# Perceiver cross-attention, eight linear-attention layers and a sparse expert feed-forward

A Trainium2 kernel in Tile, and a series of changes to it. Each change is traced through the code, then its result is given.

The kernel first runs cross-attention from 512 latents to 8704 keys, cut into 68 chunks of 128 that four head pairs take in units with a running maximum and running sums. A step list built in Python interleaves `score`, projections, `maxima`, `exponentials`, `weigh` and `sums`, and nc.tensor follows that list in code order while the other engines may be reordered. Keys and values live in `kvp`, copied scores in `sp`, and the eight PSUM banks are split over `ps_s`, `ps_j`, `ps_m` and `ps_o`. Eight layers of elementwise linear attention and a gelu network follow, with weights streamed through the pool `big`. A controller then picks one token per group for each expert, and the expert outputs are scattered back and added to the residual.

## The inputs

The reference program's inputs, by name, type and shape:

~~~text
x: float32 [1, 512, 512]
ctx_1024: float32 [1, 8192, 512]
L0_xattn_gamma_x: float32 [512]
L0_xattn_beta_x: float32 [512]
L0_xattn_gamma_l: float32 [512]
L0_xattn_beta_l: float32 [512]
L0_xattn_Wq: float32 [512, 512]
L0_xattn_Wkv: float32 [512, 1024]
L0_xattn_Wo: float32 [512, 512]
L0_attn_Wq: float32 [8, 512, 512]
L0_attn_bq: float32 [8, 512]
L0_attn_Wk: float32 [8, 512, 512]
L0_attn_bk: float32 [8, 512]
L0_attn_Wv: float32 [8, 512, 512]
L0_attn_bv: float32 [8, 512]
L0_attn_Wo: float32 [8, 512, 512]
L0_attn_bo: float32 [8, 512]
L0_attn_ln1_s: float32 [8, 512]
L0_attn_ln1_b: float32 [8, 512]
L0_attn_Wf1: float32 [8, 512, 2048]
L0_attn_bf1: float32 [8, 2048]
L0_attn_Wf2: float32 [8, 2048, 512]
L0_attn_bf2: float32 [8, 512]
L0_attn_ln2_s: float32 [8, 512]
L0_attn_ln2_b: float32 [8, 512]
L0_ffn_controller: float32 [512, 16, 4]
L0_ffn_f1: float32 [512, 16, 4, 64]
L0_ffn_f2: float32 [16, 4, 64, 512]
L0_ffn_bias: float32 [16, 4, 64]
~~~

## The kernel

This version passes the check below.

~~~python
from contextlib import ExitStack
import concourse.bass as bass
import concourse.tile as tile
from concourse import mybir
from concourse._compat import with_exitstack
from concourse.masks import make_identity
F32 = mybir.dt.float32
I32 = mybir.dt.int32
AF = mybir.ActivationFunctionType
ALU = mybir.AluOpType
AX = mybir.AxisListType
PSUM = bass.MemoryType.PSUM
DRAM = bass.MemoryType.DRAM
P = 128
D = 512
DC = D // P
T = 512
TT = T // P
CTX = 8192
BLK = 512
NBLK = CTX // BLK
SPT = 4
NT = NBLK // SPT
NCHUNK = (CTX + T) // P
HD = 64
NPAIR = 4
NL = 8
DFF = 2048
NF = DFF // P
GS = 16
NG = T // GS
NES = 64
SCALE = HD**-0.5
C_GX, C_BX, C_GL, C_BL = 0, 4, 8, 12
C_BQ, C_BK, C_BV = 16, 48, 80
C_BF1 = 112
C_EB = C_BF1 + NL * NF
NCOL = C_EB + NES // 2
R_BO, R_S1, R_B1, R_BF2, R_S2, R_B2 = range(6)
K_MASK, K_GM, K_TIE, K_PICK = 0, 512, 520, 536
NSQ = NES * (P // GS) // P
NC = K_PICK
NK = NC + NSQ * P
@with_exitstack
def perceiver_kernel(
    ctx: ExitStack, tc: tile.TileContext, x, cx, wq_x, wkv_x, wo_x, wq, wk, wv, wo, wf1, wf2,
    ctrl, f1, f2, cols, rows, consts, trig, out,
):
    nc = tc.nc
    def pool(name, bufs, space=None, stack=ctx, **kw):
        if space is not None:
            kw["space"] = space
        return stack.enter_context(tc.tile_pool(name=name, bufs=bufs, **kw))
    cpool = pool("const", 1)
    res = pool("res", 1)
    small = pool("small", 4)
    BIGW = DC * 512
    def big_tile(p, name):
        return p.tile([P, BIGW], F32, tag="big", name=name)
    ident = cpool.tile([P, P], F32, name="ident")
    make_identity(nc, ident)
    x_sb = res.tile([P, TT, D], F32, name="x_sb")
    col = cpool.tile([P, NCOL], F32, name="col")
    nc.sync.dma_start(out=col, in_=cols)
    def rsqrt_of(var, n, eps):
        ve = small.tile([P, n], F32, tag=f"ve{n}", name="ve")
        nc.vector.tensor_scalar(ve, var, eps, None, ALU.add)
        yi = small.tile([P, n], I32, tag=f"yi{n}", name="yi")
        nc.vector.tensor_scalar(yi, ve.bitcast(I32), 1, None, ALU.logical_shift_right)
        vh = small.tile([P, n], F32, tag=f"vh{n}", name="vh")
        nc.vector.tensor_scalar(vh, ve, -0.5, None, ALU.mult)
        yg = small.tile([P, n], I32, tag=f"yg{n}", name="yg")
        nc.vector.tensor_scalar(yg, yi, -1.0, float(0x5F3759DF), ALU.mult, ALU.add)
        y = yg.bitcast(F32)
        for _ in range(3):
            t = small.tile([P, n], F32, tag=f"nt{n}", name="nt")
            if n == 1:
                nc.vector.scalar_tensor_tensor(t, y, y, vh, ALU.mult, ALU.mult)
            else:
                nc.vector.tensor_tensor(t, y, y, ALU.mult)
                nc.vector.tensor_tensor(t, t, vh, ALU.mult)
            y2 = small.tile([P, n], F32, tag=f"ny{n}", name="ny")
            nc.vector.scalar_tensor_tensor(y2, t, 1.5, y, ALU.add, ALU.mult)
            y = y2
        return y
    def moments(src, n):
        mv = small.tile([P, n, 2], F32, tag=f"mv{n}", name="mv")
        for i in range(n):
            st = small.tile([P, 6], F32, tag="st", name="st")
            nc.vector.bn_stats(st, src[:, i, :])
            nc.vector.bn_aggr(mv[:, i, :], st)
        return mv
    def normalize(dst, src, n, eps):
        mv = moments(src, n)
        r = rsqrt_of(mv[:, :, 1], n, eps)
        for i in range(n):
            nc.vector.tensor_scalar(
                dst[:, i, :], src[:, i, :], mv[:, i, 0:1], r[:, i : i + 1], ALU.subtract, ALU.mult
            )
    def weights(p, src, name):
        w = big_tile(p, name)[:, : DC * 512].rearrange("p (c f) -> p c f", c=DC)
        nc.sync.dma_start(out=w, in_=src.rearrange("(c p) f -> p c f", p=P))
        return w
    xa = ExitStack()
    xpool = pool("xattn", 1, stack=xa)
    cbp = pool("x_rows", 4, stack=xa)
    xnp = pool("x_feat", 4, stack=xa)
    kvp = pool("x_kv", 27, stack=xa)
    sp = pool("x_s", 18, stack=xa)
    tmp = pool("x_tmp", 1, stack=xa)
    ps_s = pool("ps_s", 3, PSUM, stack=xa)
    ps_j = pool("ps_j", 2, PSUM, stack=xa)
    ps_m = pool("ps_m", 1, PSUM, stack=xa)
    ps_o = pool("ps_o", 1, PSUM, stack=xa)
    xa.enter_context(tc.manual_schedule(engines={nc.tensor.engine}))
    def rows_tile(name):
        return cbp.tile([P, D], F32, tag="rows", name=name)
    def kv_tile(name):
        return kvp.tile([P, BLK], F32, tag="kv", name=name)
    def bank(name, shape=None):
        return ps_j.tile(shape or [P, BLK], F32, tag="j", name=name)
    def load_rows(tiles, src):
        for t, dst in enumerate(tiles):
            nc.sync.dma_start(out=dst, in_=src[t * P : (t + 1) * P, :])
    mvs, roots = {}, {}
    def moments_of(b, t):
        if t == 0:
            mvs[b] = small.tile([P, TT, 2], F32, tag="mvx", name="mvx")
        st = small.tile([P, 6], F32, tag="st", name="st")
        nc.vector.bn_stats(st, rows_of[b][t])
        nc.vector.bn_aggr(mvs[b][:, t, :], st)
    def roots_of(b):
        roots[b] = rsqrt_of(mvs[b][:, :, 1], TT, 1e-5)
    def centre(b, t):
        src = rows_of[b][t]
        nc.vector.tensor_scalar(
            src, src, mvs[b][:, t, 0:1], roots[b][:, t : t + 1], ALU.subtract, ALU.mult
        )
    def normalizing(b):
        yield from ((moments_of, b, t) for t in range(TT))
        yield (roots_of, b)
        yield from ((centre, b, t) for t in range(TT))
    wkv = xpool.tile([P, 2, DC, D], F32, tag="wkv", name="wkv")
    ones = cpool.tile([P, HD], F32, name="ones")
    nc.gpsimd.memset(ones, 1.0)
    qT = xpool.tile([P, NPAIR, T], F32, tag="qT", name="qT")
    oT = [xpool.tile([P, 2, T], F32, tag=f"oT{p}", name=f"oT{p}") for p in range(2)]
    oT += [x_sb[:, 2 * i : 2 * i + 2, :] for i in range(2)]
    H2 = HD // 2
    k_sb, v_sb, xT, part, rows_of, trigs = {}, {}, {}, {}, {}, {}
    def transpose_rows(b, dc, gcol, bcol):
        tiles = rows_of[b]
        pt = bank("pt")
        for t in range(TT):
            nc.tensor.transpose(pt[:, t * P : (t + 1) * P], tiles[t][:, dc * P : (dc + 1) * P], ident)
        xT[b, dc] = xnp.tile([P, BLK], F32, tag="xn", name="xn")
        nc.scalar.activation(
            xT[b, dc], pt, AF.Identity,
            bias=col[:, bcol + dc : bcol + dc + 1], scale=col[:, gcol + dc : gcol + dc + 1],
        )
    def keys_of(b, j):
        pk = bank("pk")
        for dc in range(DC):
            nc.tensor.matmul(
                pk, wkv[:, 0, dc, j * P : (j + 1) * P], xT[b, dc], start=(dc == 0), stop=(dc == DC - 1)
            )
        half = j % 2
        if half == 0:
            for c in ("cos0", "sin0", "sin1", "cos1"):
                part[c] = tmp.tile([P, BLK], F32, tag=c, name=c)
        if b == 0:
            nc.scalar.copy(part["cos" + str(half)], pk)
        else:
            for i, c in enumerate(("cos", "sin")):
                nc.vector.tensor_tensor(part[c + str(half)], pk, trigs[b][:, i, :], ALU.mult)
        if half == 0:
            return
        lo, hi = part["cos0"], part["cos1"]
        if b:
            nc.gpsimd.tensor_tensor(lo, lo, part["sin1"], ALU.subtract)
            nc.gpsimd.tensor_tensor(hi, hi, part["sin0"], ALU.add)
        for p in (j - 1, j):
            k_sb[b, p] = kv_tile(f"k{b}_{p}")
            for h in range(2):
                src = slice((p % 2 * 2 + h) * H2, (p % 2 * 2 + h + 1) * H2)
                for i, half_of in enumerate((lo, hi)):
                    o = h * HD + i * H2
                    nc.sync.dma_start(out=k_sb[b, p][o : o + H2, :], in_=half_of[src, :])
    def values_of(b, t):
        pv = bank("pv")
        for dc in range(DC):
            nc.tensor.matmul(
                pv, xT[b, dc][:, t * P : (t + 1) * P], wkv[:, 1, dc, :], start=(dc == 0), stop=(dc == DC - 1)
            )
        for p in range(NPAIR):
            if t == 0:
                v_sb[b, p] = kv_tile(f"v{b}_{p}")
            nc.scalar.copy(v_sb[b, p][:, t * P : (t + 1) * P], pv[:, p * P : (p + 1) * P])
    wo_last, x_last = [], []
    def fetch_block(b):
        rows_of[b] = [rows_tile(f"cb{t}") for t in range(TT)]
        load_rows(rows_of[b], cx[(b - 1) * BLK : b * BLK, :])
        trigs[b] = xpool.tile([P, 2, BLK], F32, tag="trig", name="tg", bufs=1)
        nc.sync.dma_start(out=trigs[b], in_=trig[:, b - 1])
    def normalize_block(b):
        for f, *a in normalizing(b):
            f(*a)
    def fetch_last():
        wo_last.extend(rows_tile(f"wo{p}") for p in range(NPAIR))
        load_rows(wo_last, wo_x)
    def fetch_weights(i):
        nc.sync.dma_start(out=wkv[:, i], in_=wkv_x[:, i * D : (i + 1) * D].rearrange("(c p) f -> p c f", p=P))
    fetch_block(1)
    fetch_weights(0)
    rows_of[0] = [kv_tile(f"lat{t}") for t in range(TT)]
    load_rows(rows_of[0], x)
    fetch_weights(1)
    wqx = [kv_tile(f"wqx{c}") for c in range(DC)]
    load_rows(wqx, wq_x)
    normalize_block(1)
    for dc in range(DC):
        transpose_rows(1, dc, C_GX, C_BX)
    for j in range(DC):
        keys_of(1, j)
    fetch_block(2)
    normalize_block(0)
    normalize_block(0)
    for t in range(TT):
        values_of(1, t)
    for dc in range(DC):
        transpose_rows(0, dc, C_GL, C_BL)
    for p in range(NPAIR):
        pk = bank("pq")
        for dc in range(DC):
            nc.tensor.matmul(
                pk, wqx[dc][:, p * P : (p + 1) * P], xT[0, dc], start=(dc == 0), stop=(dc == DC - 1)
            )
        nc.vector.tensor_scalar(qT[:, p, :], pk, SCALE, None, ALU.mult)
    for j in range(DC):
        keys_of(0, j)
        values_of(0, j)
    normalize_block(2)
    STEP = 3.5
    units, met, k = [], [0] * NPAIR, 0
    while min(met) < NCHUNK:
        p = k % NPAIR
        upto = min(NCHUNK, int(2 + STEP * k)) if k else 4
        if upto > met[p]:
            units.append((p, met[p], upto))
            met[p] = upto
        k += 1
    size = [c1 - c0 for p, c0, c1 in units]
    last_of = {p: max(u for u in range(len(units)) if units[u][0] == p) for p in range(NPAIR)}
    steps = [(u, i) for u, n in enumerate(size) for i in range(n)]
    end = [sum(size[: u + 1]) - 1 for u in range(len(units))]
    todo = {}
    def at(s, f, *a):
        todo.setdefault(s, []).append((f, a))
    need = {}
    for s, (u, i) in enumerate(steps):
        need.setdefault((units[u][1] + i) // TT, s)
    begin = 0
    for b in range(2, NBLK + 1):
        work = [(0.55, transpose_rows, b, dc, C_GX, C_BX) for dc in range(DC)]
        work.append((0.0, fetch_block, b + 1) if b < NBLK else (0.0, fetch_last))
        ahead = list(normalizing(b + 1)) if b < NBLK else []
        for f, j in zip((keys_of, keys_of, values_of, keys_of, keys_of, values_of, values_of, values_of),
                        (0, 1, 0, 2, 3, 1, 2, 3)):
            work.append((3.47, f, b, j))
            if len(work) > 7:
                work += [(0.0, *ahead.pop(0)) for _ in range(min(2, len(ahead)))]
        stop = max(begin + 1, need[b] - 1)
        total, done = sum(c[0] for c in work), 0.0
        for c, f, *a in work:
            at(begin + min(int(done / total * (stop - begin)), stop - begin - 1), f, *a)
            done += c
        begin = stop
    scores, mx, mrow, alpha, mbc, es, po = {}, {}, {}, {}, {}, {}, {}
    def score(u, i):
        p, c0, c1 = units[u]
        b, o = divmod((c0 + i) * P, BLK)
        pc = [ps_s.tile([P, T], F32, tag="s", name="pc") for h in range(2)]
        for h in range(2):
            hs = slice(h * HD, (h + 1) * HD)
            nc.tensor.matmul(pc[h], k_sb[b, p][hs, o : o + P], qT[hs, p, :], start=True, stop=True)
        sc = scores[u, i] = sp.tile([P, 2, T], F32, tag="s", name="sc")
        for h in range(2):
            nc.scalar.copy(sc[:, h, :], pc[h])
            if i == 1:
                if h == 0:
                    mx[u] = xpool.tile([P, 2, T], F32, tag="mx", name="mx")
                nc.vector.tensor_tensor(mx[u][:, h, :], pc[h], scores[u, 0][:, h, :], ALU.max)
            elif i:
                nc.vector.tensor_tensor(mx[u][:, h, :], pc[h], mx[u][:, h, :], ALU.max)
    def maxima(u):
        p = units[u][0]
        new = small.tile([P, 2 * TT], F32, tag="mrow", name="mrow", bufs=8)
        for h in range(2):
            pt = bank("pmx", [P, TT, P])
            for qc in range(TT):
                nc.tensor.transpose(pt[:, qc, :], mx[u][:, h, qc * P : (qc + 1) * P], ident)
            nc.vector.tensor_reduce(new[:, h * TT : (h + 1) * TT], pt, AX.X, ALU.max)
        if p in mrow:
            nc.vector.tensor_tensor(new, new, mrow[p], ALU.max)
            a = alpha[u] = small.tile([P, 2 * TT], F32, tag="alpha", name="alpha", bufs=4)
            nc.vector.tensor_tensor(a, mrow[p], new, ALU.subtract)
            nc.scalar.activation(a, a, AF.Exp)
        mrow[p] = new
    def maxima_rows(u):
        mbc[u] = ps_m.tile([P, 2, T], F32, tag="m", name="mbc")
        m = mrow[units[u][0]]
        for c in range(2 * TT):
            h, qc = divmod(c, TT)
            nc.tensor.transpose(
                mbc[u][:, h, qc * P : (qc + 1) * P], m[:, c : c + 1].to_broadcast([P, P]), ident
            )
    def shrink(u):
        p = units[u][0]
        pa = bank("pa")
        for qc in range(TT):
            for h in range(2):
                c = h * TT + qc
                nc.tensor.matmul(
                    pa[h * HD : (h + 1) * HD, qc * P : (qc + 1) * P],
                    alpha[u][:, c : c + 1].to_broadcast([P, HD]), ident,
                    start=True, stop=True,
                )
        nc.vector.tensor_tensor(
            oT[p], oT[p], pa.unsqueeze(1).to_broadcast([P, 2, T]), ALU.mult
        )
    def exponentials(u, i):
        sc = scores[u, i]
        nc.vector.tensor_tensor(sc, sc, mbc[u], ALU.subtract)
        nc.scalar.activation(sc, sc, AF.Exp)
        if i == 1:
            es[u] = xpool.tile([P, 2, T], F32, tag="es", name="es")
            nc.gpsimd.tensor_tensor(es[u], scores[u, 0], sc, ALU.add)
        elif i:
            nc.gpsimd.tensor_tensor(es[u], es[u], sc, ALU.add)
    def weigh(u, i):
        p, c0, c1 = units[u]
        b, t = divmod(c0 + i, TT)
        if i == 0:
            if u in alpha:
                shrink(u)
            po[u] = ps_o.tile([P, T], F32, tag="o", name="po")
        for h in range(2):
            nc.tensor.matmul(
                po[u][h * HD : (h + 1) * HD, :],
                v_sb[b, p][:, t * P + h * HD : t * P + (h + 1) * HD],
                scores[u, i][:, h, :], start=(i == 0), stop=(i == c1 - c0 - 1),
            )
        if i == c1 - c0 - 1:
            gather(oT[p][:, 0, :], po[u], u)
    outT = {}
    def gather(dst, src, u):
        if u in alpha:
            nc.vector.tensor_tensor(dst, src, dst, ALU.add)
        else:
            nc.scalar.copy(dst, src)
    def sums(u):
        p = units[u][0]
        pd = bank("pd")
        for h in range(2):
            nc.tensor.matmul(pd[h * HD : (h + 1) * HD, :], ones, es[u][:, h, :], start=True, stop=True)
        gather(oT[p][:, 1, :], pd, u)
        if u == last_of[p]:
            outT[p] = kv_tile(f"out{p}")
            nc.vector.reciprocal(oT[p][:, 1, :], oT[p][:, 1, :])
            nc.vector.tensor_tensor(outT[p], oT[p][:, 0, :], oT[p][:, 1, :], ALU.mult)
    for u, n in enumerate(size):
        at(end[u], maxima, u)
        span = size[u + 1] if u + 1 < len(size) else n
        for i in range(n):
            s = end[u] + 2 + i * span // n
            at(s, exponentials, u, i)
            at(s + 2, weigh, u, i)
        at(end[u] + 1 + span + 2, sums, u)
    rank = {exponentials: 3, maxima: 2, maxima_rows: 4, weigh: 5, sums: 6}
    for u in range(len(size)):
        at(end[u] + 1, maxima_rows, u)
    for s in range(max(todo) + 1):
        if s < len(steps):
            score(*steps[s])
        for f, a in sorted(todo.get(s, []), key=lambda e: rank.get(e[0], 1)):
            f(*a)
    x_last.extend(xnp.tile([P, D], F32, tag="xn", name="xl") for t in range(TT))
    load_rows(x_last, x)
    for t in range(TT):
        pc = bank("pc")
        for p in range(NPAIR):
            nc.tensor.matmul(
                pc, outT[p][:, t * P : (t + 1) * P], wo_last[p], start=(p == 0), stop=(p == NPAIR - 1)
            )
        nc.vector.tensor_tensor(x_sb[:, t, :], pc, x_last[t], ALU.add)
    xa.close()
    big = pool("big", 2 * NT, reuse_waits="tile")
    fc_ = pool("f_c", 1)
    w_c = fc_.tile([P, DC, NES], F32, name="w_c")
    nc.sync.dma_start(out=w_c, in_=ctrl.rearrange("(c p) e -> p c e", p=P))
    cst = fc_.tile([P, NC], F32, name="cst")
    nc.sync.dma_start(out=cst, in_=consts[:, :NC])
    pick = fc_.tile([NES, NSQ, P], F32, name="pick")
    nc.sync.dma_start(
        out=pick, in_=consts[:NES, K_PICK : K_PICK + NSQ * P].rearrange("s (q r) -> s q r", q=NSQ)
    )
    def transpose_into(dst, src, t, space, tag):
        pt = space.tile([P, DC, P], F32, tag=tag, name="pt")
        for dc in range(DC):
            nc.tensor.transpose(pt[:, dc, :], src[:, dc * P : (dc + 1) * P], ident)
        nc.scalar.copy(dst[:, :, t * P : (t + 1) * P], pt)
    with ExitStack() as s_:
        mm = pool("ps_mm", 5, PSUM, stack=s_)
        acc = pool("ps_acc", 3, PSUM, stack=s_)
        cpl = pool("s_cur", 2, stack=s_)
        rpool = pool("s_rows", 1, stack=s_)
        qkv = pool("s_qkv", 2, stack=s_)
        fea = pool("s_fea", 4, stack=s_)
        hpool = pool("s_h", NF, stack=s_)
        H = T // 2
        EARLY = 5
        ncol = rpool.tile([P, C_BV - C_BQ], F32, name="ncol")
        nc.vector.tensor_scalar(ncol, col[:, C_BQ:C_BV], -1.0, None, ALU.mult)
        def elu1(ps, c, e, accum=None):
            m = qkv.tile([P, T], F32, name="m")
            nc.scalar.activation(m, ps, AF.Relu, bias=ncol[:, c - C_BQ : c - C_BQ + 1], scale=-1.0)
            r = qkv.tile([P, T], F32, name="r")
            nc.scalar.activation(r, ps, AF.Relu, bias=col[:, c : c + 1])
            nc.scalar.activation(m, m, AF.Exp, scale=-1.0)
            nc.vector.scalar_tensor_tensor(m, m, -1.0, r, ALU.add, ALU.add)
            if accum is None:
                nc.gpsimd.tensor_scalar(e, m, 1.0, None, ALU.add)
            else:
                nc.vector.tensor_scalar(e, m, 1.0, None, ALU.add, ALU.add, accum_out=accum)
        def feature(ps, w, c0, xT, t0=0, n=T):
            for dc in range(DC):
                nc.tensor.matmul(
                    ps[:, t0 : t0 + n], w[:, dc, c0 : c0 + P], xT[:, dc, t0 : t0 + n],
                    start=(dc == 0), stop=(dc == DC - 1),
                )
        def features(chunks, xT, late, done):
            held = [(mm.tile([P, T], F32, tag="mm", name="ps"), *c) for c in chunks[:EARLY]]
            for t0 in (0, H):
                for i, (ps, w, c0) in enumerate(held):
                    feature(ps, w, c0, xT, t0, H)
                    if t0:
                        done(i, ps)
                if not t0:
                    for t, src in late:
                        transpose_into(xT, src, t, acc, "acc")
            for i, (w, c0) in enumerate(chunks[EARLY:], EARLY):
                ps = mm.tile([P, T], F32, tag="mm", name="ps")
                feature(ps, w, c0, xT)
                done(i, ps)
        def residual(ps, old, bias, mv, i, t):
            g = qkv.tile([P, D], F32, tag="g", name="g", bufs=4)
            nc.vector.tensor_tensor(g, ps, bias, ALU.add)
            nc.scalar.activation(g, g, AF.Gelu_apprx_tanh)
            nc.vector.tensor_tensor(g, g, old[:, t, :], ALU.add)
            st = small.tile([P, 6], F32, tag="st", name="st")
            nc.vector.bn_stats(st, g)
            nc.vector.bn_aggr(mv[:, i, :], st)
            return g
        def norm(g, mv, r, i, new, scale, shift, t):
            nc.vector.scalar_tensor_tensor(g, g, mv[:, i, 0:1], scale, ALU.subtract, ALU.mult)
            nc.vector.scalar_tensor_tensor(new[:, t, :], g, r[:, i : i + 1], shift, ALU.mult, ALU.add)
        cur = cpl.tile([P, TT, D], F32, tag="cur", name="cur0")
        curT = cpl.tile([P, DC, T], F32, tag="curT", name="curT0")
        normalize(cur, x_sb, TT, 1e-5)
        late = []
        for t in range(TT):
            transpose_into(curT, cur[:, t, :], t, acc, "acc")
        s_.enter_context(tc.manual_schedule(engines={nc.tensor.engine}))
        for l in range(NL):
            w_k = weights(big, wk[l], f"wk{l}")
            w_q = weights(big, wq[l], f"wq{l}")
            w_v = weights(big, wv[l], f"wv{l}")
            w_o = weights(big, wo[l], f"wo{l}")
            w_1 = [weights(big, wf1[l][:, i * 512 : (i + 1) * 512], f"w1_{l}_{i}") for i in range(4)]
            w_2 = [weights(big, wf2[l][i * 512 : (i + 1) * 512, :], f"w2_{l}_{i}") for i in range(4)]
            row = []
            for i in range(6):
                rt = rpool.tile([P, D], F32, tag="row", name=f"row{l}_{i}", bufs=9)
                nc.scalar.dma_start(out=rt, in_=rows[l, i].partition_broadcast(P))
                row.append(rt)
            kf, ksum, y, vt = {}, {}, {}, {}
            def taken(i, ps):
                ac = i % DC
                if i < DC:
                    kf[ac] = fea.tile([P, T], F32, tag="k", name="kf")
                    ksum[ac] = small.tile([P, 1], F32, tag="ksum", name="ksum")
                    elu1(ps, C_BK + l * DC + ac, kf[ac], ksum[ac])
                elif i < 2 * DC:
                    qf = fea.tile([P, T], F32, tag="q", name="qf", bufs=2)
                    elu1(ps, C_BQ + l * DC + ac, qf)
                    y[ac] = fea.tile([P, T], F32, tag="y", name="y")
                    nc.vector.tensor_scalar(y[ac], qf, ksum[ac], 1e-6, ALU.mult, ALU.add)
                    nc.vector.reciprocal(y[ac], y[ac])
                    nc.gpsimd.tensor_tensor(y[ac], qf, y[ac], ALU.mult)
                else:
                    c = C_BV + l * DC + ac
                    kvs = small.tile([P, 1], F32, tag="kvs", name="kvs")
                    nc.vector.scalar_tensor_tensor(
                        kf[ac], ps, col[:, c : c + 1], kf[ac], ALU.add, ALU.mult, accum_out=kvs
                    )
                    nc.vector.tensor_scalar(y[ac], y[ac], kvs, None, ALU.mult)
                    vt[ac] = y[ac]
            chunks = [(w, ac * P) for w in (w_k, w_q, w_v) for ac in range(DC)]
            features(chunks, curT, late, taken)
            mid = cpl.tile([P, TT, D], F32, tag="cur", name="mid")
            midT = cpl.tile([P, DC, T], F32, tag="curT", name="midT")
            for t0 in (0, 2):
                po = [acc.tile([P, D], F32, tag="acc", name=f"po_{l}_{t0 + i}") for i in range(2)]
                cuts = (0, DC - 1, DC) if t0 == 0 else (0, DC)
                for a0, a1 in zip(cuts, cuts[1:]):
                    for i in range(2):
                        ts = slice((t0 + i) * P, (t0 + i + 1) * P)
                        for ac in range(a0, a1):
                            nc.tensor.matmul(
                                po[i], vt[ac][:, ts], w_o[:, ac, :], start=(ac == 0), stop=(ac == DC - 1)
                            )
                mv = small.tile([P, 2, 2], F32, tag="mv2", name="mv")
                g = [residual(po[i], cur, row[R_BO], mv, i, t0 + i) for i in range(2)]
                r = rsqrt_of(mv[:, :, 1], 2, 1e-6)
                for i in range(2):
                    norm(g[i], mv, r, i, mid, row[R_S1], row[R_B1], t0 + i)
            for t in range(2):
                transpose_into(midT, mid[:, t, :], t, acc, "acc")
            late = [(t, mid[:, t, :]) for t in (2, 3)]
            hT = {}
            def hidden(fc, ps):
                hT[fc] = hpool.tile([P, T], F32, tag="h", name="h")
                c = C_BF1 + l * NF + fc
                nc.scalar.activation(hT[fc], ps, AF.Gelu_apprx_tanh, bias=col[:, c : c + 1])
            features([(w_1[fc // 4], (fc % 4) * P) for fc in range(NF)], midT, late, hidden)
            cur = cpl.tile([P, TT, D], F32, tag="cur", name="cur")
            curT = cpl.tile([P, DC, T], F32, tag="curT", name="curT") if l + 1 < NL else None
            for t in range(TT):
                pf = acc.tile([P, D], F32, tag="acc", name="pf")
                for fc in range(NF):
                    nc.tensor.matmul(
                        pf, hT[fc][:, t * P : (t + 1) * P], w_2[fc // 4][:, fc % 4, :],
                        start=(fc == 0), stop=(fc == NF - 1),
                    )
                mv = small.tile([P, 1, 2], F32, tag="mv1", name="mv")
                g = residual(pf, mid, row[R_BF2], mv, 0, t)
                norm(g, mv, rsqrt_of(mv[:, :, 1], 1, 1e-6), 0, cur, row[R_S2], row[R_B2], t)
                if l + 1 < NL and t and t < 3:
                    transpose_into(curT, cur[:, t - 1, :], t - 1, acc, "acc")
            late = [(t, cur[:, t, :]) for t in (2, 3)]
        for t in range(TT):
            nc.vector.tensor_tensor(x_sb[:, t, :], x_sb[:, t, :], cur[:, t, :], ALU.add)
    with ExitStack() as f_:
        mm = pool("ps_mmf", 4, PSUM, stack=f_)
        acc = pool("ps_accf", 4, PSUM, stack=f_)
        fp = pool("f", 1, stack=f_)
        ft = pool("f_t", 3, stack=f_)
        fb = pool("f_b", 10, stack=f_)
        w_f1 = [weights(big, f1[:, i * 512 : (i + 1) * 512], f"f1_{i}") for i in range(8)]
        z = big_tile(fb, "z").rearrange("p (t d) -> p t d", t=TT)
        zT = big_tile(fb, "zT").rearrange("p (c t) -> p c t", c=DC)
        perm = fp.tile([NES, T], F32, name="perm")
        selT = [big_tile(fb, f"selT{dc}").rearrange("p (e g) -> p e g", e=NES) for dc in range(DC)]
        w_f2 = [weights(fb if i < 4 else big, f2[i * 512 : (i + 1) * 512, :], f"f2_{i}") for i in range(8)]
        GT = P // GS
        for t in range(TT):
            ts = slice(t * P, (t + 1) * P)
            normalize(z[:, t : t + 1], x_sb[:, t : t + 1], 1, 1e-5)
            transpose_into(zT, z[:, t, :], t, mm, "mm")
            pl = mm.tile([NES, P], F32, tag="mm", name="pl")
            for dc in range(DC):
                nc.tensor.matmul(pl, w_c[:, dc, :], zT[:, dc, ts], start=(dc == 0), stop=(dc == DC - 1))
            lg = ft.tile([NES, GT, GS], F32, name="lg")
            nc.vector.tensor_tensor(
                lg, pl.rearrange("p (g s) -> p g s", s=GS),
                cst[:NES, K_TIE : K_TIE + GS].unsqueeze(1).to_broadcast([NES, GT, GS]), ALU.add,
            )
            gm = ft.tile([NES, GT], F32, name="gm")
            nc.vector.tensor_reduce(gm, lg, AX.X, ALU.max)
            nc.vector.tensor_tensor(
                perm[:, ts].rearrange("p (g s) -> p g s", s=GS), lg,
                gm.unsqueeze(2).to_broadcast([NES, GT, GS]), ALU.is_equal,
            )
            pp = mm.tile([P, NES], F32, tag="mm", name="pp")
            nc.tensor.transpose(pp, perm[:, ts], ident[:NES, :NES])
            bd = ft.tile([P, NES, GT], F32, name="bd")
            nc.vector.tensor_tensor(
                bd, pp.unsqueeze(2).to_broadcast([P, NES, GT]),
                cst[:, K_GM : K_GM + GT].unsqueeze(1).to_broadcast([P, NES, GT]), ALU.mult,
            )
            for dc in range(DC):
                psl = mm.tile([P, NES, GT], F32, tag="mm", name="psl")
                nc.tensor.matmul(
                    psl.rearrange("p e g -> p (e g)"), z[:, t, dc * P : (dc + 1) * P],
                    bd.rearrange("p e g -> p (e g)"), start=True, stop=True,
                )
                eng = nc.scalar.copy if dc % 2 else nc.vector.tensor_copy
                eng(selT[dc].rearrange("p e (g t) -> p e g t", t=TT)[:, :, :, t], psl)
        px = []
        for q in range(NSQ):
            pe = mm.tile([P, T], F32, tag="mm", name="pe")
            nc.tensor.matmul(pe, pick[:, q, :], perm, start=True, stop=True)
            px.append(fp.tile([P, T], F32, name=f"px{q}"))
            nc.vector.tensor_tensor(px[q], pe, cst[:, K_MASK : K_MASK + T], ALU.mult)
        NPR = NES // 2
        PB = 512 // NG
        inn = fp.tile([P, NPR, NG], F32, name="inn")
        it2 = [big_tile(fb, f"it2_{q}").rearrange("p (t d) -> p t d", t=TT) for q in range(NSQ)]
        for bk in range(NPR // PB):
            pi = mm.tile([P, PB, NG], F32, tag="mm", name="pi")
            for k in range(PB):
                for e in range(2):
                    es = 2 * (bk * PB + k) + e
                    for dc in range(DC):
                        nc.tensor.matmul(
                            pi[e * HD : (e + 1) * HD, k, :],
                            w_f1[es // 8][:, dc, (es % 8) * HD : (es % 8 + 1) * HD],
                            selT[dc][:, es, :], start=(dc == 0), stop=(dc == DC - 1),
                        )
            dst = inn[:, bk * PB : (bk + 1) * PB, :]
            bcol = col[:, C_EB + bk * PB : C_EB + (bk + 1) * PB]
            nc.vector.tensor_tensor(dst, pi, bcol.unsqueeze(2).to_broadcast([P, PB, NG]), ALU.add)
            nc.vector.tensor_scalar(dst, dst, 0.0, None, ALU.max)
        for o in range(NES // 8):
            pis = [mm.tile([P, D], F32, tag="mm", name=f"pis{e}") for e in range(2)]
            for k in range(4):
                for e in range(2):
                    hs = slice(e * HD, (e + 1) * HD)
                    nc.tensor.matmul(
                        pis[e][k * NG : (k + 1) * NG, :], inn[hs, 4 * o + k, :], w_f2[o][hs, k, :],
                        start=True, stop=True,
                    )
            for e in range(2):
                it = ft.tile([P, D], F32, name="it", bufs=6)
                (nc.scalar.copy if e else nc.vector.tensor_copy)(it, pis[e])
                j = 2 * (o % 2) + e
                for t in range(TT):
                    (nc.sync if e else nc.gpsimd).dma_start(
                        out=it2[o // 2][j * NG : (j + 1) * NG, t, :],
                        in_=it.rearrange("(r t) d -> t r d", t=TT)[t],
                    )
        po = [acc.tile([P, D], F32, tag="acc", name=f"po_f{t}") for t in range(TT)]
        for q in range(NSQ):
            for t in range(TT):
                nc.tensor.matmul(
                    po[t], px[q][:, t * P : (t + 1) * P], it2[q][:, t, :], start=(q == 0), stop=(q == NSQ - 1)
                )
        for t in range(TT):
            y = ft.tile([P, D], F32, name="y")
            nc.vector.tensor_tensor(y, po[t], x_sb[:, t, :], ALU.add)
            nc.sync.dma_start(out=out[t * P : (t + 1) * P, :], in_=y)
def _constants():
    import numpy as np
    f = np.float32
    c = np.zeros((P, NK), f)
    rows = np.arange(P)
    c[:, K_MASK : K_MASK + T] = np.arange(T)[None, :] // GS % (P // GS) == rows[:, None] % (P // GS)
    c[:, K_GM : K_GM + P // GS] = np.arange(P // GS)[None, :] == rows[:, None] // GS
    c[:, K_TIE : K_TIE + GS] = np.linspace(0.0, 1e-6, GS).astype(f)
    j, k = rows // NG, rows % NG // (P // GS)
    for q in range(NSQ):
        c[8 * (2 * q + j // 2) + j % 2 + 2 * k, K_PICK + q * P + rows] = 1.0
    inv = (f(1.0) / np.power(f(10000.0), np.arange(0, HD, 2, dtype=f) / f(HD))).astype(f)
    theta = np.arange(CTX, dtype=f)[None, :] * inv[rows % (HD // 2)][:, None]
    trig = np.stack([np.cos(theta), np.sin(theta)], 1).astype(f)
    trig = trig.reshape(P, 2, NBLK, BLK).transpose(0, 2, 1, 3)
    return c, np.ascontiguousarray(trig)
def kernel(**inputs):
    import numpy as np
    import concourse.bacc as bacc
    from concourse.bass_utils import run_bass_kernel_spmd
    a = {k: np.asarray(v) for k, v in inputs.items()}
    xa, at, ff = ({k[len(s):]: v for k, v in a.items() if k.startswith(s)} for s in ("L0_xattn_", "L0_attn_", "L0_ffn_"))
    def by_feature(v):
        return v.reshape(-1, P).T
    cols = np.concatenate(
        [by_feature(v) for v in (
            xa["gamma_x"], xa["beta_x"], xa["gamma_l"], xa["beta_l"],
            at["bq"], at["bk"], at["bv"], at["bf1"], ff["bias"],
        )], axis=1,
    )
    rows = np.stack([at[k] for k in ("bo", "ln1_s", "ln1_b", "bf2", "ln2_s", "ln2_b")], axis=1)
    consts, trig = _constants()
    halves = np.arange(D).reshape(2, 4, 2, HD // 2).transpose(0, 2, 1, 3).reshape(D)
    halves = np.concatenate([halves, D + np.arange(D)])
    send = {
        "x": a["x"].reshape(T, D), "cx": a["ctx_1024"].reshape(CTX, D),
        "wq_x": xa["Wq"], "wkv_x": xa["Wkv"][:, halves], "wo_x": xa["Wo"],
        "wq": at["Wq"], "wk": at["Wk"], "wv": at["Wv"], "wo": at["Wo"], "wf1": at["Wf1"], "wf2": at["Wf2"],
        "ctrl": ff["controller"].reshape(D, NES), "f1": ff["f1"].reshape(D, NES * HD),
        "f2": ff["f2"].reshape(NES * HD, D),
        "cols": cols, "rows": rows, "consts": consts, "trig": trig,
    }
    nc = bacc.Bacc("TRN2", target_bir_lowering=False, num_devices=1)
    arrays, args = {}, []
    for name, v in send.items():
        v = np.ascontiguousarray(v)
        arrays[f"in_{name}"] = v
        args.append(
            nc.dram_tensor(f"in_{name}", v.shape, mybir.dt.from_np(v.dtype), kind="ExternalInput").ap()
        )
    out = nc.dram_tensor("out_0", (T, D), F32, kind="ExternalOutput")
    args.append(out.ap())
    with tile.TileContext(nc) as tc:
        perceiver_kernel(tc, *args)
    r = run_bass_kernel_spmd(nc, [arrays], core_ids=[0])
    return r.results[0]["out_0"].reshape(1, T, D)
~~~

## The check

Each version is built for the chip and then run in the instruction-level simulator with its race detector on. The run must end, and the outputs must be finite and agree with the reference within bounds. A version can fail by a data race (a PSUM bank conflict among them), a semaphore race, a deadlock, NaN or inf, wrong values, a read of memory that it has not written, or a refusal by the build. The simulator fills memory that was never written with NaN and refuses most reads of bytes that still belong to an earlier tile. Tile gives a tile its slot at its first write; tiles of one tag take their slots in the order in which the code first writes them, while other ready work may be reordered; a deadlock over slots is found when the kernel is built.

## Change 1, to the kernel above

~~~diff
--- before.py
+++ after.py
@@ -37,9 +37,9 @@
 C_EB = C_BF1 + NL * NF
 NCOL = C_EB + NES // 2
 R_BO, R_S1, R_B1, R_BF2, R_S2, R_B2 = range(6)
-K_MASK, K_GM, K_TIE, K_PICK = 0, 512, 520, 536
+K_ROT, K_MASK, K_GM, K_TIE, K_PICK = 0, 128, 640, 648, 664
 NSQ = NES * (P // GS) // P
-NC = K_PICK
+NC = 664
 NK = NC + NSQ * P
 @with_exitstack
 def perceiver_kernel(
@@ -47,9 +47,8 @@
     ctrl, f1, f2, cols, rows, consts, trig, out,
 ):
     nc = tc.nc
-    def pool(name, bufs, space=None, stack=ctx, **kw):
-        if space is not None:
-            kw["space"] = space
+    def pool(name, bufs, space=None, stack=ctx):
+        kw = {} if space is None else {"space": space}
         return stack.enter_context(tc.tile_pool(name=name, bufs=bufs, **kw))
     cpool = pool("const", 1)
     res = pool("res", 1)
@@ -62,6 +61,8 @@
     x_sb = res.tile([P, TT, D], F32, name="x_sb")
     col = cpool.tile([P, NCOL], F32, name="col")
     nc.sync.dma_start(out=col, in_=cols)
+    cst = cpool.tile([P, NC], F32, name="cst")
+    nc.sync.dma_start(out=cst, in_=consts[:, :NC])
     def rsqrt_of(var, n, eps):
         ve = small.tile([P, n], F32, tag=f"ve{n}", name="ve")
         nc.vector.tensor_scalar(ve, var, eps, None, ALU.add)
@@ -105,8 +106,8 @@
     xpool = pool("xattn", 1, stack=xa)
     cbp = pool("x_rows", 4, stack=xa)
     xnp = pool("x_feat", 4, stack=xa)
-    kvp = pool("x_kv", 27, stack=xa)
-    sp = pool("x_s", 18, stack=xa)
+    kvp = pool("x_kv", 24, stack=xa)
+    sp = pool("x_s", 15, stack=xa)
     tmp = pool("x_tmp", 1, stack=xa)
     ps_s = pool("ps_s", 3, PSUM, stack=xa)
     ps_j = pool("ps_j", 2, PSUM, stack=xa)
@@ -140,7 +141,12 @@
         yield from ((moments_of, b, t) for t in range(TT))
         yield (roots_of, b)
         yield from ((centre, b, t) for t in range(TT))
-    wkv = xpool.tile([P, 2, DC, D], F32, tag="wkv", name="wkv")
+    lat = [rows_tile(f"lat{t}") for t in range(TT)]
+    load_rows(lat, x)
+    wqx = [kv_tile(f"wqx{c}") for c in range(DC)]
+    load_rows(wqx, wq_x)
+    wkv = xpool.tile([P, DC, 2 * D], F32, tag="wkv", name="wkv")
+    nc.sync.dma_start(out=wkv, in_=wkv_x.rearrange("(c p) f -> p c f", p=P))
     ones = cpool.tile([P, HD], F32, name="ones")
     nc.gpsimd.memset(ones, 1.0)
     qT = xpool.tile([P, NPAIR, T], F32, tag="qT", name="qT")
@@ -162,7 +168,7 @@
         pk = bank("pk")
         for dc in range(DC):
             nc.tensor.matmul(
-                pk, wkv[:, 0, dc, j * P : (j + 1) * P], xT[b, dc], start=(dc == 0), stop=(dc == DC - 1)
+                pk, wkv[:, dc, j * P : (j + 1) * P], xT[b, dc], start=(dc == 0), stop=(dc == DC - 1)
             )
         half = j % 2
         if half == 0:
@@ -190,7 +196,7 @@
         pv = bank("pv")
         for dc in range(DC):
             nc.tensor.matmul(
-                pv, xT[b, dc][:, t * P : (t + 1) * P], wkv[:, 1, dc, :], start=(dc == 0), stop=(dc == DC - 1)
+                pv, xT[b, dc][:, t * P : (t + 1) * P], wkv[:, dc, D:], start=(dc == 0), stop=(dc == DC - 1)
             )
         for p in range(NPAIR):
             if t == 0:
@@ -208,27 +214,12 @@
     def fetch_last():
         wo_last.extend(rows_tile(f"wo{p}") for p in range(NPAIR))
         load_rows(wo_last, wo_x)
-    def fetch_weights(i):
-        nc.sync.dma_start(out=wkv[:, i], in_=wkv_x[:, i * D : (i + 1) * D].rearrange("(c p) f -> p c f", p=P))
-    fetch_block(1)
-    fetch_weights(0)
-    rows_of[0] = [kv_tile(f"lat{t}") for t in range(TT)]
-    load_rows(rows_of[0], x)
-    fetch_weights(1)
-    wqx = [kv_tile(f"wqx{c}") for c in range(DC)]
-    load_rows(wqx, wq_x)
-    normalize_block(1)
-    for dc in range(DC):
-        transpose_rows(1, dc, C_GX, C_BX)
-    for j in range(DC):
-        keys_of(1, j)
-    fetch_block(2)
+    rows_of[0] = lat
     normalize_block(0)
     normalize_block(0)
-    for t in range(TT):
-        values_of(1, t)
     for dc in range(DC):
         transpose_rows(0, dc, C_GL, C_BL)
+    fetch_block(1)
     for p in range(NPAIR):
         pk = bank("pq")
         for dc in range(DC):
@@ -239,12 +230,12 @@
     for j in range(DC):
         keys_of(0, j)
         values_of(0, j)
-    normalize_block(2)
-    STEP = 3.5
+    normalize_block(1)
+    STEP = 3
     units, met, k = [], [0] * NPAIR, 0
     while min(met) < NCHUNK:
         p = k % NPAIR
-        upto = min(NCHUNK, int(2 + STEP * k)) if k else 4
+        upto = min(NCHUNK, int(3 + STEP * k)) if k else 4
         if upto > met[p]:
             units.append((p, met[p], upto))
             met[p] = upto
@@ -260,7 +251,7 @@
     for s, (u, i) in enumerate(steps):
         need.setdefault((units[u][1] + i) // TT, s)
     begin = 0
-    for b in range(2, NBLK + 1):
+    for b in range(1, NBLK + 1):
         work = [(0.55, transpose_rows, b, dc, C_GX, C_BX) for dc in range(DC)]
         work.append((0.0, fetch_block, b + 1) if b < NBLK else (0.0, fetch_last))
         ahead = list(normalizing(b + 1)) if b < NBLK else []
@@ -394,12 +385,10 @@
             )
         nc.vector.tensor_tensor(x_sb[:, t, :], pc, x_last[t], ALU.add)
     xa.close()
-    big = pool("big", 2 * NT, reuse_waits="tile")
+    big = pool("big", 2 * NT)
     fc_ = pool("f_c", 1)
     w_c = fc_.tile([P, DC, NES], F32, name="w_c")
     nc.sync.dma_start(out=w_c, in_=ctrl.rearrange("(c p) e -> p c e", p=P))
-    cst = fc_.tile([P, NC], F32, name="cst")
-    nc.sync.dma_start(out=cst, in_=consts[:, :NC])
     pick = fc_.tile([NES, NSQ, P], F32, name="pick")
     nc.sync.dma_start(
         out=pick, in_=consts[:NES, K_PICK : K_PICK + NSQ * P].rearrange("s (q r) -> s q r", q=NSQ)
@@ -653,6 +642,9 @@
     import numpy as np
     f = np.float32
     c = np.zeros((P, NK), f)
+    for m in range(P):
+        lo = m % HD < HD // 2
+        c[m + HD // 2 if lo else m - HD // 2, K_ROT + m] = -1.0 if lo else 1.0
     rows = np.arange(P)
     c[:, K_MASK : K_MASK + T] = np.arange(T)[None, :] // GS % (P // GS) == rows[:, None] % (P // GS)
     c[:, K_GM : K_GM + P // GS] = np.arange(P // GS)[None, :] == rows[:, None] // GS
~~~

The change projects only block 0 up front, interleaves block 1 with scoring, recuts the units with STEP = 3, cuts kvp to 24 and sp to 15, and moves cst and the constant columns. Two things are to be checked: whether 15 sp slots suffice for the score tiles live until weigh under nc.tensor's fixed order, and whether 24 kvp slots suffice for the live k_sb, v_sb and wqx tiles.

The sizes are 4, 6, 9, 12, 11, 12, 12, so unit 5 takes steps 42 to 53 and unit 6 takes 54 to 65. `weigh(5, i)` stands at step 57 + i. When step 65 begins, `weigh(5, 7)` is the last release, and the 15 slots of `sp` hold scores 8 to 11 of unit 5 and 0 to 10 of unit 6. Score 11 of unit 6 needs a sixteenth.

The next release is `weigh(5, 8)`, rank 5 of step 65, behind `maxima(6)`, rank 2, whose transposes read `mx[6]`. Its last update reads `pc[h]` after `nc.scalar.copy(sc[:, h, :], pc[h])`. The Trainium skill's PSUM page has ScalarE and VectorE reads of one bank collide, so the two are serialised in code order. The copy waits for the slot, the update for the copy, `maxima` for the update, `weigh` for `maxima`, and the slot for `weigh`.

In `kvp`, step 44 brings exactly 24 live tiles. Block 5 exceeds 24, but the score at 56, `weigh(5, 1)` at 58 and the score at 60 release three slots before step 65.

Verdict: it deadlocks.

Result: the version deadlocked.

~~~text
DeadlockException: Deadlock detected!
Tile tg_2363 (needed by I-2364, InstDMACopy from kernel.py::210) is waiting for a slot of tag 'trig' of pool 'xattn' (bufs=1); all of that tag's slots are held by tg_1953.
Tile sc_2343 (needed by I-2344, InstTensorCopy from kernel.py::279) is waiting for a slot of tag 's' of pool 'x_s' (bufs=15); all of that tag's slots are held by sc_1898, sc_1912, sc_1975, sc_1989, sc_2039, sc_2070, sc_2085, sc_2120, sc_2170, sc_2184, sc_2231, sc_2256, sc_2270, sc_2294, sc_2308.
Tile cb0_2909 (needed by I-2913, InstDMACopy from kernel.py::125) is waiting for a slot of tag 'rows' of pool 'x_rows' (bufs=4); all of that tag's slots are held by cb0_2355, cb1_2356, cb2_2357, cb3_2358.
If the tiles on a line above must be live at the same time, raise bufs= for their tag or give some of them another tag.
[cut]
~~~

## Change 2, to the kernel above

~~~diff
--- before.py
+++ after.py
@@ -47,9 +47,8 @@
     ctrl, f1, f2, cols, rows, consts, trig, out,
 ):
     nc = tc.nc
-    def pool(name, bufs, space=None, stack=ctx, **kw):
-        if space is not None:
-            kw["space"] = space
+    def pool(name, bufs, space=None, stack=ctx):
+        kw = {} if space is None else {"space": space}
         return stack.enter_context(tc.tile_pool(name=name, bufs=bufs, **kw))
     cpool = pool("const", 1)
     res = pool("res", 1)
@@ -62,6 +61,8 @@
     x_sb = res.tile([P, TT, D], F32, name="x_sb")
     col = cpool.tile([P, NCOL], F32, name="col")
     nc.sync.dma_start(out=col, in_=cols)
+    cst = cpool.tile([P, NC], F32, name="cst")
+    nc.sync.dma_start(out=cst, in_=consts[:, :NC])
     def rsqrt_of(var, n, eps):
         ve = small.tile([P, n], F32, tag=f"ve{n}", name="ve")
         nc.vector.tensor_scalar(ve, var, eps, None, ALU.add)
@@ -105,8 +106,8 @@
     xpool = pool("xattn", 1, stack=xa)
     cbp = pool("x_rows", 4, stack=xa)
     xnp = pool("x_feat", 4, stack=xa)
-    kvp = pool("x_kv", 27, stack=xa)
-    sp = pool("x_s", 18, stack=xa)
+    kvp = pool("x_kv", 26, stack=xa)
+    sp = pool("x_s", 17, stack=xa)
     tmp = pool("x_tmp", 1, stack=xa)
     ps_s = pool("ps_s", 3, PSUM, stack=xa)
     ps_j = pool("ps_j", 2, PSUM, stack=xa)
@@ -140,7 +141,12 @@
         yield from ((moments_of, b, t) for t in range(TT))
         yield (roots_of, b)
         yield from ((centre, b, t) for t in range(TT))
-    wkv = xpool.tile([P, 2, DC, D], F32, tag="wkv", name="wkv")
+    lat = [rows_tile(f"lat{t}") for t in range(TT)]
+    load_rows(lat, x)
+    wqx = [kv_tile(f"wqx{c}") for c in range(DC)]
+    load_rows(wqx, wq_x)
+    wkv = xpool.tile([P, DC, 2 * D], F32, tag="wkv", name="wkv")
+    nc.sync.dma_start(out=wkv, in_=wkv_x.rearrange("(c p) f -> p c f", p=P))
     ones = cpool.tile([P, HD], F32, name="ones")
     nc.gpsimd.memset(ones, 1.0)
     qT = xpool.tile([P, NPAIR, T], F32, tag="qT", name="qT")
@@ -162,7 +168,7 @@
         pk = bank("pk")
         for dc in range(DC):
             nc.tensor.matmul(
-                pk, wkv[:, 0, dc, j * P : (j + 1) * P], xT[b, dc], start=(dc == 0), stop=(dc == DC - 1)
+                pk, wkv[:, dc, j * P : (j + 1) * P], xT[b, dc], start=(dc == 0), stop=(dc == DC - 1)
             )
         half = j % 2
         if half == 0:
@@ -190,7 +196,7 @@
         pv = bank("pv")
         for dc in range(DC):
             nc.tensor.matmul(
-                pv, xT[b, dc][:, t * P : (t + 1) * P], wkv[:, 1, dc, :], start=(dc == 0), stop=(dc == DC - 1)
+                pv, xT[b, dc][:, t * P : (t + 1) * P], wkv[:, dc, D:], start=(dc == 0), stop=(dc == DC - 1)
             )
         for p in range(NPAIR):
             if t == 0:
@@ -208,27 +214,12 @@
     def fetch_last():
         wo_last.extend(rows_tile(f"wo{p}") for p in range(NPAIR))
         load_rows(wo_last, wo_x)
-    def fetch_weights(i):
-        nc.sync.dma_start(out=wkv[:, i], in_=wkv_x[:, i * D : (i + 1) * D].rearrange("(c p) f -> p c f", p=P))
-    fetch_block(1)
-    fetch_weights(0)
-    rows_of[0] = [kv_tile(f"lat{t}") for t in range(TT)]
-    load_rows(rows_of[0], x)
-    fetch_weights(1)
-    wqx = [kv_tile(f"wqx{c}") for c in range(DC)]
-    load_rows(wqx, wq_x)
-    normalize_block(1)
-    for dc in range(DC):
-        transpose_rows(1, dc, C_GX, C_BX)
-    for j in range(DC):
-        keys_of(1, j)
-    fetch_block(2)
+    rows_of[0] = lat
     normalize_block(0)
     normalize_block(0)
-    for t in range(TT):
-        values_of(1, t)
     for dc in range(DC):
         transpose_rows(0, dc, C_GL, C_BL)
+    fetch_block(1)
     for p in range(NPAIR):
         pk = bank("pq")
         for dc in range(DC):
@@ -239,12 +230,12 @@
     for j in range(DC):
         keys_of(0, j)
         values_of(0, j)
-    normalize_block(2)
-    STEP = 3.5
+    normalize_block(1)
+    STEP = 3
     units, met, k = [], [0] * NPAIR, 0
     while min(met) < NCHUNK:
         p = k % NPAIR
-        upto = min(NCHUNK, int(2 + STEP * k)) if k else 4
+        upto = min(NCHUNK, int(5 + STEP * k)) if k else 4
         if upto > met[p]:
             units.append((p, met[p], upto))
             met[p] = upto
@@ -260,7 +251,7 @@
     for s, (u, i) in enumerate(steps):
         need.setdefault((units[u][1] + i) // TT, s)
     begin = 0
-    for b in range(2, NBLK + 1):
+    for b in range(1, NBLK + 1):
         work = [(0.55, transpose_rows, b, dc, C_GX, C_BX) for dc in range(DC)]
         work.append((0.0, fetch_block, b + 1) if b < NBLK else (0.0, fetch_last))
         ahead = list(normalizing(b + 1)) if b < NBLK else []
@@ -394,7 +385,7 @@
             )
         nc.vector.tensor_tensor(x_sb[:, t, :], pc, x_last[t], ALU.add)
     xa.close()
-    big = pool("big", 2 * NT, reuse_waits="tile")
+    big = pool("big", 2 * NT)
     fc_ = pool("f_c", 1)
     w_c = fc_.tile([P, DC, NES], F32, name="w_c")
     nc.sync.dma_start(out=w_c, in_=ctrl.rearrange("(c p) e -> p c e", p=P))
~~~

The change projects only block 0 up front, interleaves block 1 with scoring, recuts the units to int(5 + STEP * k) with STEP = 3, sets kvp to 26 and sp to 17, and adds an early cst load. Two things are to be checked: whether the kvp slots a new block needs are freed by earlier nc.tensor work, and whether sp holds the longest unit's scores until weigh releases them.

Units 4 and 5 give pair 0 chunks 4 to 16 at steps 37 to 49 and pair 1 chunks 8 to 19 at 50 to 61. `keys_of(4, 3)` falls at step 41 and `keys_of(5, 3)` at step 59. At 41 the live tiles are one of block 0, two of block 1, seven of block 2 and eight each of blocks 3 and 4. At 59 they are four of block 2, six of block 3 and eight each of blocks 4 and 5. Both sums are 26, later blocks repeat 25 or 26 every 48 steps, and `kvp` has 26 slots, so no write waits on later nc.tensor work.

At `end[u]`, `maxima(u)` reads `mx[u]`, whose update follows the score copy, and that step's `weigh` comes after it. Scores weighed at that step therefore still count. Step 36 has 14 of unit 3 and three of unit 2, weighed at 36, 37 and 38. Step 49 has 13 of unit 4 and four of unit 3. Step 39 has 14 and 3. Each sum is 17, later units reach 12 + 4, and `sp` has 17 slots. The copy of step 40's score would be an eighteenth, but it can wait for `weigh(3, 0)`, which stands in that step and needs nothing from it.

Verdict: it passes the check.

Result: the version passed the check.

## Change 3, on top of change 2

~~~diff
--- before.py
+++ after.py
@@ -37,9 +37,9 @@
 C_EB = C_BF1 + NL * NF
 NCOL = C_EB + NES // 2
 R_BO, R_S1, R_B1, R_BF2, R_S2, R_B2 = range(6)
-K_MASK, K_GM, K_TIE, K_PICK = 0, 512, 520, 536
+K_ROT, K_MASK, K_GM, K_TIE, K_PICK = 0, 128, 640, 648, 664
 NSQ = NES * (P // GS) // P
-NC = K_PICK
+NC = 664
 NK = NC + NSQ * P
 @with_exitstack
 def perceiver_kernel(
@@ -107,7 +107,7 @@
     cbp = pool("x_rows", 4, stack=xa)
     xnp = pool("x_feat", 4, stack=xa)
     kvp = pool("x_kv", 26, stack=xa)
-    sp = pool("x_s", 17, stack=xa)
+    sp = pool("x_s", 16, stack=xa)
     tmp = pool("x_tmp", 1, stack=xa)
     ps_s = pool("ps_s", 3, PSUM, stack=xa)
     ps_j = pool("ps_j", 2, PSUM, stack=xa)
@@ -389,8 +389,6 @@
     fc_ = pool("f_c", 1)
     w_c = fc_.tile([P, DC, NES], F32, name="w_c")
     nc.sync.dma_start(out=w_c, in_=ctrl.rearrange("(c p) e -> p c e", p=P))
-    cst = fc_.tile([P, NC], F32, name="cst")
-    nc.sync.dma_start(out=cst, in_=consts[:, :NC])
     pick = fc_.tile([NES, NSQ, P], F32, name="pick")
     nc.sync.dma_start(
         out=pick, in_=consts[:NES, K_PICK : K_PICK + NSQ * P].rearrange("s (q r) -> s q r", q=NSQ)
@@ -644,6 +642,9 @@
     import numpy as np
     f = np.float32
     c = np.zeros((P, NK), f)
+    for m in range(P):
+        lo = m % HD < HD // 2
+        c[m + HD // 2 if lo else m - HD // 2, K_ROT + m] = -1.0 if lo else 1.0
     rows = np.arange(P)
     c[:, K_MASK : K_MASK + T] = np.arange(T)[None, :] // GS % (P // GS) == rows[:, None] % (P // GS)
     c[:, K_GM : K_GM + P // GS] = np.arange(P // GS)[None, :] == rows[:, None] // GS
~~~

The change cuts sp from 17 to 16 slots, drops the second cst load so that only the early one remains, and shifts the constant columns behind a new K_ROT block. Two things are to be checked: whether the columns read through cst and pick match those _constants writes, and whether each sp slot score needs is released by a weigh that nc.tensor can reach without that score's copy.

`K_MASK` spans columns 128 to 639, `K_GM` 640 to 647 and `K_TIE` 648 to 663, and `NC = 664` makes `cst` cover all of them. `pick` reads 512 columns from 664, which ends at `NK` = 1176. `_constants` fills its array through the same names, so every reader finds its column.

Unit 2 takes steps 12 to 22 with 11 scores, and unit 3 takes 23 to 36 with 14. `weigh(2, i)` stands at 26 + 14i // 11, so scores 7 to 10 are weighed at 34, 36, 37 and 38. When step 36 begins, the 16 slots of `sp` hold scores 8 to 10 of unit 2 and 0 to 12 of unit 3. Score 13 needs a seventeenth.

`weigh(2, 8)`, rank 5 of step 36, follows `maxima(3)`, rank 2, on nc.tensor. `maxima(3)` transposes `mx[3]`, last updated from `pc[h]` after `nc.scalar.copy(sc[:, h, :], pc[h])`, because two engines may not read one PSUM bank together (the Trainium skill's PSUM page). The copy needs the slot, `mx[3]` the copy, `maxima(3)` that update, and the slot's release needs `maxima(3)`. None of these four can proceed.

Verdict: it deadlocks.

Result: the version deadlocked.

~~~text
DeadlockException: Deadlock detected!
Tile tg_1475 (needed by I-1476, InstDMACopy from kernel.py::210) is waiting for a slot of tag 'trig' of pool 'xattn' (bufs=1); all of that tag's slots are held by tg_1078.
Tile cb0_1866 (needed by I-1870, InstDMACopy from kernel.py::125) is waiting for a slot of tag 'rows' of pool 'x_rows' (bufs=4); all of that tag's slots are held by cb0_1467, cb1_1468, cb2_1469, cb3_1470.
Tile sc_1495 (needed by I-1496, InstTensorCopy from kernel.py::279) is waiting for a slot of tag 's' of pool 'x_s' (bufs=16); all of that tag's slots are held by sc_1065, sc_1097, sc_1130, sc_1155, sc_1186, sc_1201, sc_1236, sc_1251, sc_1290, sc_1334, sc_1348, sc_1371, sc_1385, sc_1409, sc_1420, sc_1462.
If the tiles on a line above must be live at the same time, raise bufs= for their tag or give some of them another tag.
[cut]
~~~
